# A change to a kernel

A Trainium2 kernel in raw Bass. Each change is traced through the code before it is run; then its result is given, and at the end why.

## The inputs

From the reference program:

~~~python
kernel_name = 'mk_rec_standalone_d1_rec_r8_d6fe87'
~~~

The reference program's inputs, by name, type and shape:

~~~text
r_dense_inputs: float32 [2048, 8]
r_sparse_inputs: int32 [2048, 3]
r_seq_inputs: int32 [2048, 40, 2]
r_item_inputs: int32 [2048, 2]
L0_rec_emb_sparse: float32 [3, 12500, 64]
L0_rec_emb_seq: float32 [2, 12500, 64]
L0_rec_att_W1: float32 [512, 80]
L0_rec_att_b1: float32 [80]
L0_rec_att_W2: float32 [80, 40]
L0_rec_att_b2: float32 [40]
L0_rec_att_Wf: float32 [40, 1]
L0_rec_att_bf: float32 [1]
L0_rec_bn_gamma: float32 [456]
L0_rec_bn_beta: float32 [456]
L0_rec_bn_mean: float32 [456]
L0_rec_bn_var: float32 [456]
L0_rec_ffn_W1: float32 [456, 80]
L0_rec_ffn_b1: float32 [80]
L0_rec_ffn_a1: float32 [80]
L0_rec_ffn_W2: float32 [80, 40]
L0_rec_ffn_b2: float32 [40]
L0_rec_ffn_a2: float32 [40]
L0_rec_out_W: float32 [40, 1]
L0_rec_out_b: float32 [1]
~~~

## The kernel

This version passes the check below. Parts that the changes do not touch are left out, as marked.

~~~python
from contextlib import ExitStack
import concourse.bass as bass
from concourse import mybir
F32 = mybir.dt.float32
I32 = mybir.dt.int32
BF16 = mybir.dt.bfloat16
ALU = mybir.AluOpType
ACT = mybir.ActivationFunctionType
AX = mybir.AxisListType
P = 128
MASKED = -2.0 ** 32 + 1
BN_EPS = 0.001
def build(nc, dense, sparse, seq, item, emb_sparse, emb_seq, att_w1, att_b1, att_w2, att_b2, att_wf, att_bf,
          bn_gamma, bn_beta, bn_mean, bn_var, ffn_w1, ffn_b1, ffn_a1, ffn_w2, ffn_b2, ffn_a2, out_w, out_b, identity, out):
    ROWS, L, NB = seq.shape
    V, E = emb_seq.shape[1:]
    NS, ND = sparse.shape[1], dense.shape[1]
    D = NB * E
    A1, A2 = att_w2.shape
    H1, H2 = ffn_w2.shape
    TILES = ROWS // P
    PAIRS = TILES // 2
    G = 4
    GROUPS = L // G
    N = G * P
    SEQ, NX = L * NB, L * NB + NB
    W = 2 * P
# ... lines 28 to 36 stand in the diff
    SD = L - MP
    MC = MP * P
    MK = MP * NB
    VH = V // 2
    CH = -(-VH // P)
    FULL = VH // CH
# ... lines 43 to 45 left out
    PER = 5
    AHEAD = 13
    MADE = 16
    RANGES = [(0, 13), (13, 25), (25, 37), (37, 49)]
    PIECES = len(RANGES) * NB
    SLOTS = 3
    assert FULL == P - 1 and 0 < SHORT < CH and (2 * CH) % HOTS == 0 and AHEAD + SHARE * PER + 1 == CH and RANGES[-1][1] == CH and V % 2 == 0 and MP == G - 1
    assert D == P and A2 <= UP and TILES % 2 == 0 and GROUPS % 2 == 0 and GROUPS == 10
    key_rows = nc.dram_tensor("key_rows", (2, (TILES + 1) * MK, P), F32).ap()
    seq_table = emb_seq.rearrange("n v e -> (n v) e")
    sparse_table = emb_sparse.rearrange("n v e -> (n v) e")
    USER, ITEM, DENSE = (0, D), (D, D), (2 * D, ND)
    SPARSE_A, SPARSE_B = (2 * D + ND, 2 * E), (2 * D + ND + 2 * E, (NS - 2) * E)
    CHUNKS = [USER, ITEM, DENSE, SPARSE_A, SPARSE_B]
    ctx = ExitStack()
    with ctx:
# ... lines 62 to 65 left out
        def sem(name):
            return ctx.enter_context(nc.semaphore(name))
        raw = sb("raw", [P, TILES + 1, NX], I32)
        raw_sparse = sb("raw_sparse", [P, TILES, NS], I32)
        idx_sparse = sb("idx_sparse", [P, TILES, NS], I32)
        wrap = sb("wrap", [P, NX])
        table_start = sb("table_start", [P, NX])
        idx = [sb(f"idx{h}", [P, NX], I32) for h in range(2)]
        masked = [sb(f"masked{h}", [P, L], I32) for h in range(2)]
        masked_logit = sb("masked_logit", [P, L])
        hist = sb("hist", [P, 2, L * D])
        split = [sb(f"split{n}", [P, CH, SPLITS, 2 * E], BF16) for n in range(NB)]
        spare = HOTS * NB * MC // 2
        pool = sb("pool", [P, spare + N // 2 + 2 * D])
        hot = pool[:, 0:spare].bitcast(BF16).rearrange("p (h c) -> p h c", h=HOTS)
        PIECE = RANGES[0][1] * 2 * E
        staged = [hist[:, 1, k * PIECE:(k + 1) * PIECE].rearrange("p (c e) -> p c e", e=2 * E) for k in range(SLOTS)]
        keys = [sb(f"keys{h}", [P, 2, NB * MC]) for h in range(2)]
        RB, RC = 3, NB * MC // 3
        rel = [sb(f"rel{h}", [P, RB, RC + 8], BF16) for h in range(2)]
        lane = sb("lane", [P, 1], I32)
# ... lines 87 to 91 left out
        items = sb("items", [P, 2, D])
        sparse_rows = sb("sparse_rows", [P, TILES, NS * E])
        dense_rows = sb("dense_rows", [P, TILES + 1, ND])
        dense_now = sb("dense_now", [P, 2, ND])
        ident = sb("ident", [P, P])
# ... lines 97 to 105 left out
        fw1 = sb("fw1", [P, len(CHUNKS), H1])
        fb1 = sb("fb1", [H1, 1])
        fa1 = sb("fa1", [H1, 1])
        fw2 = sb("fw2", [H1, H2])
        fb2 = sb("fb2", [H2, 1])
        fa2 = sb("fa2", [H2, 1])
        ow = sb("ow", [H2, 1])
        ob = sb("ob", [1, 1])
# ... lines 114 to 123 left out
        KEYS = (TILES + 1) * MK
# ... lines 125 to 131 left out
        logit = sb("logit", [P, L])
        neg_max = sb("neg_max", [P, 1])
        weight = sb("weight", [P, L])
# ... lines 135 to 138 left out
        part = sb("part", [H1, ROWS])
        x_sparse = pool[:, 0:2 * W].rearrange("p (k w) -> p k w", k=2)
        z1, n1, y1 = (pool[0:H1, (2 + i) * W:(3 + i) * W] for i in range(3))
        z2, n2, y2 = (pool[0:H2, (5 + i) * W:(6 + i) * W] for i in range(3))
        score = pool[0:1, 8 * W:8 * W + ROWS]
        assert 8 * W + ROWS <= spare
        turned = [ps(f"turned{s}") for s in range(2)]
        pre1 = [ps(f"pre1{s}") for s in range(2)]
        mid = ps("mid")
        sums = ps("sums")
        grown = [ps(f"grown{n}") for n in range(NB)]
        pre2, logits = mid[:, 0:N // 2], mid[:, N // 2:N // 2 + L]
        even_acc, odd_acc = sums[:, 0:D], sums[:, D:2 * D]
# ... lines 152 to 157 left out
        dense_ready = sem("dense_ready")
        ident_ready = sem("ident_ready")
        w1_ready = sem("w1_ready")
        bn_step = sem("bn_step")
        bn_ready = sem("bn_ready")
        std_ready = sem("std_ready")
# ... lines 164 to 170 stand in the diff
        fold_ready = sem("fold_ready")
        group_turned = sem("group_turned")
        group_copied = sem("group_copied")
        product_ready = sem("product_ready")
        layer1_done = sem("layer1_done")
        item_added = sem("item_added")
# ... lines 177 to 187 left out
        sum_step = sem("sum_step")
        user_step = sem("user_step")
        user_ready = sem("user_ready")
        sparse_idx_step = sem("sparse_idx_step")
        sparse_idx_ready = sem("sparse_idx_ready")
# ... lines 193 to 198 left out
        piece_ready = sem("piece_ready")
# ... lines 200 to 206 left out
        rel_ready = sem("rel_ready")
        rel_used = sem("rel_used")
        hot_ready = sem("hot_ready")
        hot_used = sem("hot_used")
        grown_done = sem("grown_done")
        picked_ready = sem("picked_ready")
        rows_turned = sem("rows_turned")
        rows_copied = sem("rows_copied")
        sparse_turned = sem("sparse_turned")
        sparse_copied = sem("sparse_copied")
        part_done = sem("part_done")
        part_ready = sem("part_ready")
        user_turned = sem("user_turned")
        user_copied = sem("user_copied")
        ffn1_done = sem("ffn1_done")
        z1_step = sem("z1_step")
        y1_ready = sem("y1_ready")
        ffn2_done = sem("ffn2_done")
        z2_ready = sem("z2_ready")
        n2_ready = sem("n2_ready")
        y2_ready = sem("y2_ready")
        score_done = sem("score_done")
        score_ready = sem("score_ready")
        def wait(eng, semaphore, count):
            eng.wait_ge(semaphore, count)
            eng.nop(nofuse=True)
        block = ctx.enter_context(nc.Block())
        @block.sync
        def _(sp):
# ... lines 236 to 238 left out
            with nc.allow_non_contiguous_dma(reason="short index rows and vectors by partition"):
                sp.dma_start(raw[:, 0, 0:SEQ], seq_t[:, 0, :]).then_inc(idx_loaded, 16)
                sp.dma_start(raw[:, 0, SEQ:NX], item_tiles[:, 0, :]).then_inc(idx_loaded, 16)
                sp.dma_start(ident[:, :], identity).then_inc(ident_ready, 16)
                sp.dma_start(raw[:, 1:TILES, 0:SEQ], seq_t[:, 1:TILES, :]).then_inc(seq_rest_loaded, 16)
                sp.dma_start(w1_raw[:, :, :], att_w1.rearrange("(c p) n -> p c n", p=P)).then_inc(att_weights_loaded, 16)
                sp.dma_start(b1[:, :], att_b1.rearrange("(p o) -> p o", o=1)).then_inc(att_weights_loaded, 16)
                sp.wait_ge(padded, 1)
                sp.dma_start(w2[:, 0:A2], att_w2).then_inc(att_weights_loaded, 16)
                for half in range(2):
                    rows = slice(UP * half, UP * half + A2)
                    sp.dma_start(b2[rows, :], att_b2.rearrange("(p o) -> p o", o=1)).then_inc(att_weights_loaded, 16)
                    sp.dma_start(wf[rows, half:half + 1], att_wf).then_inc(att_weights_loaded, 16)
                sp.dma_start(bf[:, :], att_bf.rearrange("(p o) -> p o", o=1).broadcast_to([P, 1]))\
                    .then_inc(att_weights_loaded, 16)
                sp.dma_start(dense_rows[:, 0:TILES, :], dense.rearrange("(t p) n -> p t n", p=P)).then_inc(ffn_weights_loaded, 16)
                for c, (first, k) in enumerate(CHUNKS):
                    sp.dma_start(fw1[0:k, c, :], ffn_w1[first:first + k, :]).then_inc(ffn_weights_loaded, 16)
                    for v, vector in enumerate((bn_gamma, bn_beta, bn_mean, bn_var)):
                        sp.dma_start(bn[0:k, v, c:c + 1], vector[first:first + k].rearrange("(p o) -> p o", o=1))\
                            .then_inc(ffn_weights_loaded, 16)
                for tile, vector in ((fb1, ffn_b1), (fa1, ffn_a1), (fb2, ffn_b2), (fa2, ffn_a2), (ob, out_b)):
                    sp.dma_start(tile[:, :], vector.rearrange("(p o) -> p o", o=1)).then_inc(ffn_weights_loaded, 16)
                sp.dma_start(fw2[:, :], ffn_w2).then_inc(ffn_weights_loaded, 16)
                sp.dma_start(ow[:, :], out_w).then_inc(ffn_weights_loaded, 16)
                sp.dma_start(raw[:, 1:TILES, SEQ:NX], item_tiles[:, 1:TILES, :]).then_inc(idx_rest_loaded, 16)
                sp.dma_start(raw_sparse[:, :, :], sparse_tiles).then_inc(idx_rest_loaded, 16)
            def load_keys(half, tile):
                for kind in range(2):
# ... lines 268 to 290 stand in the diff
        ATT_LOADS = 16 * 8
        FFN_LOADS = 16 * (1 + 5 * len(CHUNKS) + 7)
        @block.gpsimd
        def _(gp):
# ... lines 295 to 324 stand in the diff
            pe.wait_ge(att_weights_loaded, ATT_LOADS)
            pe.wait_ge(w1_ready, 1)
            pe.sem_inc(hot_used, HOTS)
            pe.wait_ge(keys_ready, 1)
            for kind in range(2):
                last = nc.tensor.transpose(grown[1][0:(TILES + 1) * MK, kind * P:(kind + 1) * P], key_half[:, kind, :],
                                           ident[:, :])
            last.then_inc(keys_turned, 1)
            pe.wait_ge(fold_ready, 1)
            pe.wait_ge(keys_copied, 1)
            def turn_user(tile):
                pe.wait_ge(user_ready, tile + 3)
                nc.tensor.transpose(sums[:, 2 * P:3 * P], user[:, :], ident[:, :]).then_inc(user_turned, 1)
            def part_of(tile, half):
                pe.wait_ge(user_copied, tile + 1)
                for c in (1, 2, 0):
                    k = CHUNKS[c][1]
                    last = nc.tensor.matmul(sums[0:H1, 3 * P:4 * P], fw1[0:k, c, :], x[half][0:k, c, :], start=(c == 1),
                                            stop=(c == 0))
                last.then_inc(part_done, 1)
            def grow(tile, half, first, end):
                for c in range(first, end):
                    slot = (half * CH + c) % HOTS
                    for r, (begin, _) in enumerate(RANGES):
                        if c == begin:
                            pe.wait_ge(piece_ready, NB * (r + 1))
                    pe.wait_ge(hot_ready, tile * CH + (c + 1))
                    for n in range(NB):
                        for k in range(SPLITS):
# ... lines 354 to 359 stand in the diff
                def turn_group(g):
                    pe.wait_ge(group_landed[half][g], 16 * NB * (1 if g == LAST else G) * (pair + 1))
                    for j in range(1 if g == LAST else G):
                        step = g * G + j
                        done = nc.tensor.transpose(turned[g % 2][:, j * P:(j + 1) * P],
                                                   hist[:, half, step * D:(step + 1) * D], ident[:, :])
                    if g == LAST:
                        pe.wait_ge(picked_ready, tile + 1)
                        for n in range(NB):
                            done = nc.tensor.matmul(turned[g % 2][n * E:(n + 1) * E, P:N], fold[:, :], picked[:, n, :],
                                                    start=True, stop=True)
                    done.then_inc(group_turned, 1)
                def turn_rows():
                    for j in range(MP):
                        last = nc.tensor.transpose(turned[0][:, j * P:(j + 1) * P], hist_t[:, LAST % 2, (j + 1) * P:(j + 2) * P],
                                                   ident[:, :])
                    last.then_inc(rows_turned, 1)
                def layer1(g):
                    pe.wait_ge(group_copied, base + (g + 1))
                    nc.tensor.matmul(pre1[g % 2][0:A1, :], w1_hist[:, :], hist_t[:, g % 2, :], start=True, stop=False)
                    pe.wait_ge(product_ready, base + (g + 1))
                    nc.tensor.matmul(pre1[g % 2][0:A1, :], w1_prod, prod_t[:, g % 2, :], start=False, stop=True)\
                        .then_inc(layer1_done, 1)
                def layer2(g):
                    pe.wait_ge(hidden1_ready, base + (g + 1))
                    for k in range(2):
                        last = nc.tensor.matmul(pre2[UP * k:UP * (k + 1), :], w2[:, :],
                                                hidden1[:, g % 2, k * N // 2:(k + 1) * N // 2], start=True, stop=True)
                    last.then_inc(layer2_done, 1)
                def logits_of(g):
                    pe.wait_ge(hidden2_ready, base + (g + 1))
                    for j in range(2):
                        last = nc.tensor.matmul(logits[:, g * G + 2 * j:g * G + 2 * j + 2],
                                                hidden2[:, j * P:(j + 1) * P], wf[:, :], start=True, stop=True)
                    return last
                pe.wait_ge(items_landed[half], 16 * NB * (pair + 1))
                pe.wait_ge(dense_ready, tile + 1)
                if not first:
                    pe.wait_ge(softmax_step, tile * 2 - 1)
                nc.tensor.transpose(mid[:, 0:P], items[:, half, :], ident[:, :])
                nc.tensor.transpose(mid[0:ND, P:2 * P], dense_now[:, half, :], ident[:, :]).then_inc(item_turned, 1)
                if not first:
# ... lines 402 to 404 left out
                nc.tensor.matmul(mid[0:A1, 0:P], w1_item[:, :], item_t[:, :], start=True, stop=True).then_inc(item_part_done, 1)
                for g in range(GROUPS):
                    if g < SHARE:
                        at, to, other = AHEAD + g * PER, tile, half
                        ends = [at + 2, at + 4, CH if g == SHARE - 1 else at + PER]
                    elif g > SHARE and not last:
                        at, to, other = (g - SHARE - 1) * PER, tile + 1, 1 - half
# ... lines 412 to 417 stand in the diff
                    layer1(g)
                    grow(to, other, ends[0], ends[1])
                    if g >= 2:
                        logits_of(g - 2)
                    if g == 0:
                        pe.wait_ge(item_part_ready, tile + 1)
                    if g >= 1:
                        layer2(g - 1)
                    if not first and g == len(ROWS_AT):
                        turn_user(tile - 1)
                    if not first and g == len(ROWS_AT) + 1:
                        part_of(tile - 1, 1 - half)
                    grow(to, other, ends[1], ends[2])
                turn_rows()
                logits_of(LAST - 1)
                layer2(LAST)
                if not last:
                    grow(tile + 1, 1 - half, 2 * PER, AHEAD)
                logits_of(LAST).then_inc(logits_done, 1)
            for half in range(2):
                body(half, half, 0, half == 0, False)
            with pe.Fori(1, PAIRS - 1) as pair:
                for half in range(2):
# ... lines 441 to 478 stand in the diff
                if p == USER_AT + 1:
                    part_of(TILES - 1, 1)
            ffn2(PAIRS - 1)
            output(PAIRS - 1)
        @block.scalar
        def _(act):
            act.sem_inc(rows_copied, 1)
            def relate(half):
                return nc.scalar.activation(rel[half][:, :, 0:RC], keys[half][:, 0, :].rearrange("p (a b) -> p a b", a=RB),
                                            ACT.Identity, bias=lane_key[:, :])
            def load_piece(q):
                n, (first, end), k = q % NB, RANGES[q // NB], q % SLOTS
                body = emb_seq[n, 0:2 * FULL * CH, :].rearrange("(p c) e -> p (c e)", c=2 * CH)
                act.dma_start(staged[k][0:112, 0:end - first, :], body[0:112, first * 2 * E:end * 2 * E]).then_inc(piece_landed[k], 16)
                act.dma_start(staged[k][112:FULL, 0:end - first, :], body[112:FULL, first * 2 * E:end * 2 * E])\
                    .then_inc(piece_landed[k], 16)
                held = min(end, SHORT) - first
                if held > 0:
                    tail = emb_seq[n, 2 * (FULL * CH + first):2 * (FULL * CH + first + held), :].rearrange("c e -> (c e)").unsqueeze(0)
                    act.dma_start(staged[k][FULL:P, 0:held, :], tail).then_inc(piece_landed[k], 16)
            landed = [0] * SLOTS
            def split_high(q):
                n, (first, end), k = q % NB, RANGES[q // NB], q % SLOTS
                landed[k] += 16 * (3 if first < SHORT else 2)
                act.wait_ge(piece_landed[k], landed[k])
                nc.scalar.copy(split[n][:, first:end, 0, :], staged[k][:, 0:end - first, :]).then_inc(high_ready, 1)
            def split_middle(q):
                n, (first, end), k = q % NB, RANGES[q // NB], q % SLOTS
                act.wait_ge(rest_ready, q + 1)
                nc.scalar.copy(split[n][:, first:end, 1, :], staged[k][:, 0:end - first, :]).then_inc(middle_ready, 1)
                if q + SLOTS < PIECES:
                    act.wait_ge(piece_ready, q + 1)
                    load_piece(q + SLOTS)
            def load_keys(half, tile):
                for kind in range(2):
                    rows = key_rows[kind, tile * MK:(tile + 1) * MK, :].rearrange("m b -> (m b)")
                    act.dma_start(keys[half][:, kind, :], rows.unsqueeze(0).broadcast_to([P, MK * P]))\
# ... lines 516 to 519 left out
            for q in range(PIECES):
# ... lines 521 to 523 left out
                if q == 3:
                    act.wait_ge(keys_turned, 1)
                    nc.scalar.copy(key_t[:, :, :], grown[1][0:(TILES + 1) * MK, 0:2 * P].rearrange("r (k b) -> r k b", k=2))\
# ... lines 527 to 533 left out
                if q == 5:
                    act.wait_ge(lanes_ready, 1)
                    act.wait_ge(keys_landed[0], 32)
                    relate(0).then_inc(rel_ready, 1)
            split_middle(PIECES - 1)
            act.wait_ge(ffn_weights_loaded, FFN_LOADS)
            act.wait_ge(padded, 1)
            nc.scalar.activation(std[:, :], bn[:, 3, :], ACT.Sqrt, bias=eps[:, :]).then_inc(std_ready, 1)
            act.wait_ge(bn_ready, 1)
            def normalised(to, c, region):
                k = CHUNKS[c][1]
                return nc.scalar.activation(to, region, ACT.Identity, scale=bn_scale[0:k, c:c + 1],
                                            bias=bn_shift[0:k, c:c + 1])
            def final_user(tile, half):
                act.wait_ge(user_turned, tile + 1)
                normalised(x[half][:, 0, :], 0, sums[:, 2 * P:3 * P]).then_inc(user_copied, 1)
            def final_part(tile):
                wait(act, part_done, tile + 1)
                nc.scalar.activation(part[:, bass.ds(tile * P, P)], sums[0:H1, 3 * P:4 * P], ACT.Identity, bias=fb1[:, :])\
                    .then_inc(part_ready, 1)
            def weigh(tile):
                act.preload_act_table(ACT.Exp)
                act.wait_ge(max_ready, tile + 1)
# ... lines 557 to 562 stand in the diff
                    act.wait_ge(group_turned, base + (g + 1))
                    nc.scalar.copy(hist_t[:, slot, :], turned[slot][:, :]).then_inc(group_copied, 1)
                def sigmoid1(g, slot):
                    act.wait_ge(item_added, base + (g + 1))
                    nc.scalar.activation(hidden1[:, slot, :], pre1[slot][0:A1, :], ACT.Sigmoid).then_inc(hidden1_ready, 1)
                def sigmoid2(g):
                    act.wait_ge(layer2_done, base + (g + 1))
                    nc.scalar.activation(hidden2[:, :], pre2[:, :], ACT.Sigmoid, bias=b2[:, :])\
                        .then_inc(hidden2_ready, 1)
                act.wait_ge(item_turned, tile + 1)
                nc.scalar.copy(item_t[:, :], mid[:, 0:P])
                normalised(x[half][:, 1, :], 1, mid[:, 0:P])
                normalised(x[half][0:ND, 2, :], 2, mid[0:ND, P:2 * P]).then_inc(item_copied, 1)
                copy_group(0, 0)
                act.wait_ge(item_part_done, tile + 1)
                nc.scalar.activation(item_part[:, :], mid[0:A1, 0:P], ACT.Identity, bias=b1[:, :]).then_inc(item_part_ready, 1)
# ... lines 579 to 584 stand in the diff
                        weigh(tile - 1)
                    sigmoid1(g, g % 2)
                    if not first and g == len(ROWS_AT):
                        final_user(tile - 1, 1 - half)
                    if not first and g == len(ROWS_AT) + 1:
                        final_part(tile - 1)
                    if g == 3 and not last:
                        act.wait_ge(keys_landed[1 - half], 32 * (pair + (1 + half)))
                        act.wait_ge(rel_used, tile + 1)
                        relate(1 - half).then_inc(rel_ready, 1)
                act.wait_ge(rows_turned, tile + 1)
                nc.scalar.copy(hist[:, half, SD * D:L * D], turned[0][:, 0:MC]).then_inc(rows_copied, 1)
                sigmoid2(LAST - 1)
                sigmoid2(LAST)
            for half in range(2):
                body(half, half, 0, half == 0, False)
            with act.Fori(1, PAIRS - 1) as pair:
                for half in range(2):
                    body(pair * 2 + half, half, pair, False, False)
# ... lines 604 to 624 stand in the diff
                    final_user(TILES - 1, 1)
                if p == USER_AT + 1:
                    final_part(TILES - 1)
            add_bias2(PAIRS - 1)
            score_of(PAIRS - 1)
        @block.vector
        def _(dve):
# ... lines 632 to 639 left out
            nc.vector.memset(raw[:, TILES, :], 0)
            nc.vector.memset(dense_rows[:, TILES, :], 0.0)
            dve.sem_inc(user_ready, 2)
            dve.sem_inc(sum_step, 2 * L)
            nc.vector.memset(masked_logit[:, :], MASKED)
            nc.vector.memset(eps[:, :], BN_EPS)
            for n in range(NB):
                last = nc.vector.memset(table_start[:, n:NX:NB], float(n * V))
            last.then_inc(padded, 1)
            dve.wait_ge(padded, 1)
            def row_numbers(tile, half):
                before = tile * 3
                nc.vector.tensor_scalar(wrap[:, :], raw[:, tile, :], 0.0, float(V), ALU.is_lt, ALU.mult).then_inc(idx_step, 1)
                dve.wait_ge(idx_step, before + 1)
                nc.vector.tensor_tensor(wrap[:, :], wrap[:, :], raw[:, tile, :], ALU.add).then_inc(idx_step, 1)
# ... lines 655 to 657 left out
                nc.vector.tensor_tensor(idx[half][:, :], wrap[:, :], table_start[:, :], ALU.add).then_inc(idx_ready, 1)
                nc.vector.tensor_scalar(masked[half][:, :].rearrange("p (g j k) -> p g j k", j=2, k=2),
                                        raw[:, tile, 0:SEQ:NB].rearrange("p (g k j) -> p g j k", k=2, j=2),
# ... lines 661 to 665 left out
            def rest(q):
                n, (first, end), k = q % NB, RANGES[q // NB], q % SLOTS
                dve.wait_ge(high_ready, q + 1)
                whole = staged[k][:, 0:end - first, :]
                nc.vector.tensor_tensor(whole, whole, split[n][:, first:end, 0, :], ALU.subtract).then_inc(rest_ready, 1)
            def low(q):
                n, (first, end), k = q % NB, RANGES[q // NB], q % SLOTS
                dve.wait_ge(middle_ready, q + 1)
                nc.vector.tensor_tensor(split[n][:, first:end, 2, :], staged[k][:, 0:end - first, :], split[n][:, first:end, 1, :],
                                        ALU.subtract).then_inc(piece_ready, 1)
            def heat(tile, half, first, end):
                for c in range(first, end):
                    slot = (half * CH + c) % HOTS
                    dve.wait_ge(hot_used, tile * CH + (c + 1))
                    last = nc.vector.tensor_scalar(hot[:, slot, :], rel[half][:, :, 0:RC], float(c), None, ALU.is_equal)
                    last.then_inc(hot_ready, 1)
# ... lines 682 to 692 left out
            nc.vector.tensor_scalar(lane_key[:, :], lane[:, :], -float(CH), None, ALU.mult).then_inc(lanes_ready, 1)
            dve.wait_ge(ident_ready, 16)
            nc.vector.tensor_tensor(fold[:, :], ident[:, 0:E], ident[:, E:2 * E], ALU.add).then_inc(fold_ready, 1)
# ... lines 696 to 709 left out
            for k, of in ((0, pair_of), (1, odd_of)):
                for t in range(TILES + 1):
                    last = nc.vector.tensor_copy(by_table[k][:, t, :, :], of[:, t, :].rearrange("p (j n) -> p j n", n=NB))
            last.then_inc(keys_ready, 1)
            for q in range(2, PIECES):
                rest(q)
                low(q - 1)
                if q == 6:
                    dve.wait_ge(rel_ready, 1)
# ... lines 719 to 727 left out
            settled(nc.vector.tensor_scalar(v, bn[:, 3, :], BN_EPS, None, ALU.add))
            dve.wait_ge(std_ready, 1)
            settled(nc.vector.reciprocal(r, std[:, :]))
            settled(nc.vector.tensor_tensor(t, r, r, ALU.mult))
            settled(nc.vector.tensor_tensor(t, t, v, ALU.mult))
            settled(nc.vector.tensor_scalar(t, t, -0.5, 1.5, ALU.mult, ALU.add))
            settled(nc.vector.tensor_tensor(r, r, t, ALU.mult))
            settled(nc.vector.tensor_tensor(bn_scale[:, :], bn[:, 0, :], r, ALU.mult))
            settled(nc.vector.tensor_tensor(t, bn[:, 2, :], bn_scale[:, :], ALU.mult))
            nc.vector.tensor_tensor(bn_shift[:, :], bn[:, 1, :], t, ALU.subtract).then_inc(bn_ready, 1)
            def sparse_numbers():
                nc.vector.tensor_scalar(wrap_sparse[:, :, :], raw_sparse[:, :, :], 0.0, float(V), ALU.is_lt, ALU.mult)\
                    .then_inc(sparse_idx_step, 1)
                dve.wait_ge(sparse_idx_step, 1)
                nc.vector.tensor_tensor(wrap_sparse[:, :, :], wrap_sparse[:, :, :], raw_sparse[:, :, :], ALU.add)\
# ... lines 743 to 747 left out
                for n in range(NS):
                    last = nc.vector.tensor_scalar(idx_sparse[:, :, n], wrap_sparse[:, :, n], float(n * V), None, ALU.add)
                last.then_inc(sparse_idx_ready, 1)
            nc.vector.tensor_copy(dense_now[:, 0, :], dense_rows[:, 0, :]).then_inc(dense_ready, 1)
            def add_group(tile, half, g):
                before = tile * L + 2 * L
                for k in range(G):
                    row = hist[:, half, (g * G + k) * D:(g * G + k + 1) * D]
                    column = g * G + k // 2 + 2 * (k % 2)
                    by = weight[:, column:column + 1]
                    acc = odd_acc if k % 2 else even_acc
                    if g == 0 and k < 2:
                        nc.vector.tensor_scalar(acc, row, by, None, ALU.mult).then_inc(sum_step, 1)
                    else:
                        dve.wait_ge(sum_step, before + (g * G + k - 1))
                        nc.vector.scalar_tensor_tensor(acc, row, by, acc, ALU.mult, ALU.add).then_inc(sum_step, 1)
            def user_row(tile):
                dve.wait_ge(sum_step, tile * L + 3 * L)
                nc.vector.tensor_scalar(odd_sum[:, :], odd_acc, inv_total[:, :], None, ALU.mult).then_inc(user_step, 1)
                dve.wait_ge(user_step, tile + 1)
                nc.vector.scalar_tensor_tensor(user[:, :], even_acc, inv_total[:, :], odd_sum[:, :], ALU.mult, ALU.add)\
                    .then_inc(user_ready, 1)
            def add_rows(tile, half, step):
                if step == 0:
                    wait(dve, weights_ready, tile + 1)
                    nc.vector.reciprocal(inv_total[:, :], total[:, :])
                for g in ROWS_AT[step]:
                    if g == LAST:
                        dve.wait_ge(rows_copied, tile + 1)
# ... lines 777 to 782 stand in the diff
                    dve.wait_ge(group_copied, base + (g + 1))
                    nc.vector.tensor_tensor(prod_t[:, slot, :].rearrange("p (l b) -> p l b", b=P),
                                            turned[slot][:, :].rearrange("p (l b) -> p l b", b=P),
                                            item_t[:, :].unsqueeze(1).broadcast_to([P, G, P]), ALU.mult)\
                        .then_inc(product_ready, 1)
                def add_item(g, slot):
                    dve.wait_ge(layer1_done, base + (g + 1))
                    columns = pre1[slot][0:A1, :].rearrange("p (l b) -> p l b", b=P)
                    nc.vector.tensor_tensor(columns, columns, item_part[:, :].unsqueeze(1).broadcast_to([A1, G, P]),
                                            ALU.add).then_inc(item_added, 1)
                def pick():
                    dve.wait_ge(hot_used, tile * CH + (CH + HOTS))
                    for n in range(NB):
                        last = nc.vector.scalar_tensor_tensor(picked[:, n, :], keys[half][:, 1, n * MC:(n + 1) * MC],
                                                              upper[:, :], grown[n][:, 0:MC], ALU.is_equal, ALU.mult)
                    last.then_inc(picked_ready, 1)
                row_numbers(tile + 1, 1 - half)
                nc.vector.tensor_copy(dense_now[:, 1 - half, :], dense_rows[:, tile + 1, :]).then_inc(dense_ready, 1)
                wait(dve, item_copied, tile + 1)
                product(0, 0)
                for g in range(GROUPS):
                    if g < SHARE:
                        first_hot, to, other = MADE + g * PER, tile, half
                        ends = [min(CH, first_hot + 3), min(CH, first_hot + PER)]
                        first_hot = min(CH, first_hot)
                    elif last:
                        first_hot, to, other, ends = 0, tile, half, [0, 0]
                    elif g == SHARE:
                        first_hot, to, other, ends = 0, tile + 1, 1 - half, [0, 4]
# ... lines 812 to 823 stand in the diff
                    add_item(g, g % 2)
                    heat(to, other, ends[0], ends[1])
                    if not first and g < len(ROWS_AT):
                        add_rows(tile - 1, 1 - half, g)
                    if first and g == 1:
                        sparse_numbers()
                if not last:
                    heat(tile + 1, 1 - half, 14, MADE)
                dve.wait_ge(logits_done, tile + 1)
                nc.vector.tensor_scalar(logit[:, :], logits, bf[:, :], None, ALU.add).then_inc(softmax_step, 1)
                wait(dve, softmax_step, tile * 2 + 1)
# ... lines 835 to 837 left out
            heat(0, 0, AHEAD, MADE)
            dve.wait_ge(idx_rest_loaded, 32)
            for half in range(2):
                body(half, half, 0, half == 0, False)
            with dve.Fori(1, PAIRS - 1) as pair:
                for half in range(2):
# ... lines 844 to 868 stand in the diff
INPUTS = ["r_dense_inputs", "r_sparse_inputs", "r_seq_inputs", "r_item_inputs", "L0_rec_emb_sparse", "L0_rec_emb_seq",
          "L0_rec_att_W1", "L0_rec_att_b1", "L0_rec_att_W2", "L0_rec_att_b2", "L0_rec_att_Wf", "L0_rec_att_bf",
          "L0_rec_bn_gamma", "L0_rec_bn_beta", "L0_rec_bn_mean", "L0_rec_bn_var", "L0_rec_ffn_W1", "L0_rec_ffn_b1",
          "L0_rec_ffn_a1", "L0_rec_ffn_W2", "L0_rec_ffn_b2", "L0_rec_ffn_a2", "L0_rec_out_W", "L0_rec_out_b"]
def kernel(**inputs):
    import numpy as _np
# ... lines 875 to 885 left out
    rows = inputs["r_dense_inputs"].shape[0]
    args.append(nc.dram_tensor("out_0_dram", (rows, 1), _mybir.dt.float32, kind="ExternalOutput").ap())
# ... lines 888 to 890 left out
~~~

## The check

Each version is built for the chip and then run in the instruction-level simulator with its race detector on. The run must end, and the outputs must be finite and agree with the reference within bounds. A version can fail by a data race, a semaphore race, a deadlock, NaN or inf, wrong values, a read of memory that it has not written, or a refusal by the build. The simulator fills memory that was never written with NaN and refuses most reads of bytes that still belong to an earlier tile. The race detector takes semaphore waits and drains, with what follows from them, as order. Queue order serves between TensorE's matmuls and transposes, except in the row-tile case below; on another engine it does not order a compute instruction's write after an earlier compute instruction's read, whatever the distance. It also counts as data races, when nothing orders them, two engines on one PSUM bank and 32-partition quadrant, reads included; two matmuls from different row tiles of one tiling mode into one bank and quadrant; and two Pool instructions in which different Q7 cores both read or both write the same 16 partitions, the cores being counted from each operand's start partition. A wait on an engine's compute instruction covers its earlier compute instructions. Most reads of SBUF or PSUM bytes last written under another tensor's name are refused, padding included.

## Change 1, to the kernel above

~~~diff
--- before.py
+++ after.py
@@ -28,9 +28,9 @@
     SHARE = 7
     ROWS_AT = ((0, 1, 2, 3, 4), (5, 6, 7, 8, 9))
     PACE = 5
-    USER_AT = 2
-    FETCHED = 10
-    LANES = P // TILES
+    USER_AT = 6
+    FETCHED = 20
+    SOONER = 5
     UP = 64
     MP = 3
     LAST = GROUPS - 1
@@ -164,7 +164,7 @@
         idx_ready = sem("idx_ready")
         idx_step = sem("idx_step")
         items_landed = [sem(f"items_landed{h}") for h in range(2)]
-        sparse_fetched = [sem(f"sparse_fetched{p}") for p in range(2)]
+        sparse_fetched = [sem(f"sparse_fetched{p}") for p in range(-(-FETCHED // (2 * NS)))]
         sparse_landed = [sem(f"sparse_landed{p}") for p in range(PAIRS)]
         group_landed = [[sem(f"group{g}_landed{h}") for g in range(GROUPS)] for h in range(2)]
         lane_numbered = sem("lane_numbered")
@@ -268,23 +268,26 @@
                     rows = key_rows[kind, bass.ds(tile * MK, MK), :].rearrange("m b -> (m b)")
                     sp.dma_start(keys[half][:, kind, :], rows.unsqueeze(0).broadcast_to([P, MK * P]))\
                         .then_inc(keys_landed[half], 16)
-            taken = [sp.alloc_register(f"row_number{i}") for i in range(FETCHED)]
+            taken = [sp.alloc_register(f"row_number{i}") for i in range(2 * NS)]
             halves = sparse_table.rearrange("v (h e) -> v h e", h=2)
-            def fetch_rows(first, end):
-                for lane in range(first, end):
-                    sp.load(taken, idx_sparse[lane:lane + 1, :, :].rearrange("p t n -> p (t n)")[:, 0:FETCHED])
-                    for i in range(FETCHED):
+            lanes = [(first, lane) for first in range(0, FETCHED, 2 * NS) for lane in range(P)]
+            def fetch_rows(stage):
+                for first, lane in lanes[stage * len(lanes) // TILES:(stage + 1) * len(lanes) // TILES]:
+                    count = min(2 * NS, FETCHED - first)
+                    numbers = idx_sparse[lane:lane + 1, :, :].rearrange("p t n -> p (t n)")
+                    sp.load(taken[0:count], numbers[:, first:first + count])
+                    for i in range(count):
                         row = sp.snap(taken[i], min_val=0, max_val=NS * V - 1)
-                        tile, n = i // NS, i % NS
+                        tile, n = (first + i) // NS, i % NS
                         sp.dma_start(sparse_rows[lane:lane + 1, tile, n * E:(n + 1) * E].rearrange("p (h e) -> p h e", h=2),
                                      halves[bass.ds(row, 1), :, :]).then_inc(sparse_fetched[tile // 2], 16)
             sp.wait_ge(sparse_idx_ready, 1)
-            fetch_rows(0, LANES)
+            fetch_rows(0)
             for tile in range(TILES - 1):
                 sp.wait_ge(picked_ready, tile + 1)
                 if tile + 2 < TILES:
                     load_keys(tile % 2, tile + 2)
-                fetch_rows((tile + 1) * LANES, (tile + 2) * LANES)
+                fetch_rows(tile + 1)
             sp.wait_ge(score_ready, PAIRS)
             sp.dma_start(out.rearrange("r o -> o r"), score[:, :]).then_inc(stored, 16)
             sp.wait_ge(stored, 16)
@@ -295,30 +298,34 @@
             def gather(rows, table, index, landed):
                 gp.indirect_dma_start(rows, None, table, bass.IndirectOffsetOnAxis(ap=index, axis=0)).then_inc(landed, 16)
             gp.iota(lane[:, :], [[0, 1]], base=0, channel_multiplier=1).then_inc(lane_numbered, 1)
-            with gp.Fori(0, PAIRS) as pair:
-                for half in range(2):
-                    tile = pair * 2 + half
-                    wait(gp, idx_ready, tile + 1)
-                    wait(gp, sum_step, tile * L + PACE * G)
-                    if half == 1:
-                        wait(gp, piece_ready, PIECES)
-                    for n in range(NB):
-                        gather(items[:, half, n * E:(n + 1) * E], seq_table, idx[half][:, SEQ + n:SEQ + n + 1],
-                               items_landed[half])
-                    for g in range(GROUPS):
-                        if g == PACE:
-                            wait(gp, user_ready, tile + 1)
-                        for k in range(NB if g == LAST else G * NB):
-                            c = g * G * NB + k
-                            gather(hist[:, half, c * E:(c + 1) * E], seq_table, idx[half][:, c:c + 1],
-                                   group_landed[half][g])
-            gp.wait_ge(sparse_idx_ready, 1)
-            for tile in range(TILES):
-                for n in range(NS):
-                    if tile * NS + n < FETCHED:
-                        continue
+            def gather_tile(tile, half):
+                wait(gp, idx_ready, tile + 1)
+                wait(gp, sum_step, tile * L + PACE * G)
+                if half == 1:
+                    wait(gp, piece_ready, PIECES)
+                for n in range(NB):
+                    gather(items[:, half, n * E:(n + 1) * E], seq_table, idx[half][:, SEQ + n:SEQ + n + 1],
+                           items_landed[half])
+                for g in range(GROUPS):
+                    if g == PACE:
+                        wait(gp, user_ready, tile + 1)
+                    for k in range(NB if g == LAST else G * NB):
+                        c = g * G * NB + k
+                        gather(hist[:, half, c * E:(c + 1) * E], seq_table, idx[half][:, c:c + 1],
+                               group_landed[half][g])
+            def gather_sparse(first, end):
+                for number in range(max(first * 2 * NS, FETCHED), end * 2 * NS):
+                    tile, n = number // NS, number % NS
                     gather(sparse_rows[:, tile, n * E:(n + 1) * E], sparse_table, idx_sparse[:, tile, n:n + 1],
                            sparse_landed[tile // 2])
+            with gp.Fori(0, PAIRS - 1) as pair:
+                for half in range(2):
+                    gather_tile(pair * 2 + half, half)
+            gather_tile(TILES - 2, 0)
+            gp.wait_ge(sparse_idx_ready, 1)
+            gather_sparse(0, SOONER)
+            gather_tile(TILES - 1, 1)
+            gather_sparse(SOONER, PAIRS)
         @block.tensor
         def _(pe):
             pe.wait_ge(ident_ready, 16)
@@ -354,6 +361,47 @@
                             last = nc.tensor.matmul(grown[n][:, 0:MC], split[n][:, c, k, :], hot[:, slot, n * MC:(n + 1) * MC],
                                                     start=(c == 0 and k == 0), stop=(c == CH - 1 and k == SPLITS - 1))
                     last.then_inc(hot_used, 1)
+            def turn_sparse(p):
+                fetched = min(max(FETCHED - 2 * NS * p, 0), 2 * NS)
+                if fetched > 0:
+                    pe.wait_ge(sparse_fetched[p], 16 * P * fetched)
+                if fetched < 2 * NS:
+                    pe.wait_ge(sparse_landed[p], 16 * (2 * NS - fetched))
+                for h in range(2):
+                    rows = sparse_rows[:, 2 * p + h, :]
+                    nc.tensor.transpose(grown[0][:, h * P:(h + 1) * P], rows[:, 0:2 * E], ident[:, :])
+                    last = nc.tensor.transpose(grown[0][0:SPARSE_B[1], W + h * P:W + (h + 1) * P], rows[:, 2 * E:NS * E],
+                                               ident[:, :])
+                last.then_inc(sparse_turned, 1)
+            def ffn1(p):
+                pe.wait_ge(sparse_copied, p + 1)
+                nc.tensor.matmul(grown[1][0:H1, 0:W], fw1[:, 3, :], x_sparse[:, 0, :], start=True, stop=False)
+                nc.tensor.matmul(grown[1][0:H1, 0:W], fw1[0:SPARSE_B[1], 4, :], x_sparse[0:SPARSE_B[1], 1, :], start=False,
+                                 stop=True).then_inc(ffn1_done, 1)
+            def ffn2(p):
+                pe.wait_ge(y1_ready, p + 1)
+                if 0 < p < SOONER:
+                    pe.wait_ge(score_ready, p)
+                to = sums if p < SOONER else mid
+                nc.tensor.matmul(to[0:H2, 0:W], fw2[:, :], y1[:, :], start=True, stop=True).then_inc(ffn2_done, 1)
+            def output(p):
+                pe.wait_ge(y2_ready, p + 1)
+                if p > 0:
+                    pe.wait_ge(score_ready, p)
+                to = sums[0:1, W:2 * W] if p < SOONER else pre1[1][0:1, 0:W]
+                nc.tensor.matmul(to, ow[:, :], y2[:, :], start=True, stop=True).then_inc(score_done, 1)
+            def sooner_rounds():
+                pe.wait_ge(part_ready, TILES - 1)
+                pe.wait_ge(picked_ready, TILES)
+                for p in range(SOONER):
+                    turn_sparse(p)
+                    if p > 0:
+                        ffn2(p - 1)
+                    ffn1(p)
+                    if p > 0:
+                        output(p - 1)
+                ffn2(SOONER - 1)
+                output(SOONER - 1)
             grow(0, 0, 0, AHEAD)
             def body(tile, half, pair, first, last):
                 base = tile * GROUPS
@@ -412,6 +460,8 @@
                         ends = [at + 2, at + 4, at + PER]
                     else:
                         at, to, other, ends = 0, tile, half, [0, 0, 0]
+                    if last and g == SHARE:
+                        sooner_rounds()
                     if g < LAST:
                         turn_group(g + 1)
                     grow(to, other, at, ends[0])
@@ -441,38 +491,13 @@
                     body(pair * 2 + half, half, pair, False, False)
             for half in range(2):
                 body(TILES - 2 + half, half, PAIRS - 1, False, half == 1)
-            def turn_sparse(p):
-                fetched = min(max(FETCHED - 2 * NS * p, 0), 2 * NS)
-                if fetched > 0:
-                    pe.wait_ge(sparse_fetched[p], 16 * P * fetched)
-                if fetched < 2 * NS:
-                    pe.wait_ge(sparse_landed[p], 16 * (2 * NS - fetched))
-                for h in range(2):
-                    rows = sparse_rows[:, 2 * p + h, :]
-                    nc.tensor.transpose(turned[1][:, h * P:(h + 1) * P], rows[:, 0:2 * E], ident[:, :])
-                    last = nc.tensor.transpose(turned[1][0:SPARSE_B[1], W + h * P:W + (h + 1) * P], rows[:, 2 * E:NS * E],
-                                               ident[:, :])
-                last.then_inc(sparse_turned, 1)
-            def ffn1(p):
-                pe.wait_ge(sparse_copied, p + 1)
-                nc.tensor.matmul(pre1[0][0:H1, 0:W], fw1[:, 3, :], x_sparse[:, 0, :], start=True, stop=False)
-                nc.tensor.matmul(pre1[0][0:H1, 0:W], fw1[0:SPARSE_B[1], 4, :], x_sparse[0:SPARSE_B[1], 1, :], start=False,
-                                 stop=True).then_inc(ffn1_done, 1)
-            def ffn2(p):
-                pe.wait_ge(y1_ready, p + 1)
-                nc.tensor.matmul(pre2[0:H2, 0:W], fw2[:, :], y1[:, :], start=True, stop=True).then_inc(ffn2_done, 1)
-            def output(p):
-                pe.wait_ge(y2_ready, p + 1)
-                if p > 0:
-                    pe.wait_ge(score_ready, p)
-                nc.tensor.matmul(pre1[1][0:1, 0:W], ow[:, :], y2[:, :], start=True, stop=True).then_inc(score_done, 1)
             pe.wait_ge(softmax_step, TILES * 2)
-            for p in range(PAIRS):
+            for p in range(SOONER, PAIRS):
                 turn_sparse(p)
-                if p > 0:
+                if p > SOONER:
                     ffn2(p - 1)
                 ffn1(p)
-                if p > 0:
+                if p > SOONER:
                     output(p - 1)
                 if p == USER_AT:
                     turn_user(TILES - 1)
@@ -557,6 +582,26 @@
                 nc.scalar.activation(weight[:, :], logit[:, :], ACT.Exp, bias=neg_max[:, :], accum_out=total[:, :])\
                     .then_inc(weights_ready, 1)
                 act.preload_act_table(ACT.Sigmoid)
+            def copy_sparse(p):
+                act.wait_ge(sparse_turned, p + 1)
+                k = SPARSE_B[1]
+                normalised(x_sparse[:, 0, :], 3, grown[0][:, 0:W])
+                normalised(x_sparse[0:k, 1, :], 4, grown[0][0:k, W:2 * W]).then_inc(sparse_copied, 1)
+            def add_bias2(p):
+                act.wait_ge(ffn2_done, p + 1)
+                nc.scalar.activation(z2[:, :], (sums if p < SOONER else mid)[0:H2, 0:W], ACT.Identity, bias=fb2[:, :]).then_inc(z2_ready, 1)
+            def score_of(p):
+                act.wait_ge(score_done, p + 1)
+                nc.scalar.activation(score[:, p * W:(p + 1) * W], sums[0:1, W:2 * W] if p < SOONER else pre1[1][0:1, 0:W], ACT.Sigmoid, bias=ob[:, :])\
+                    .then_inc(score_ready, 1)
+            def sooner_rounds():
+                for p in range(SOONER):
+                    copy_sparse(p)
+                    if p > 0:
+                        add_bias2(p - 1)
+                        score_of(p - 1)
+                add_bias2(SOONER - 1)
+                score_of(SOONER - 1)
             def body(tile, half, pair, first, last):
                 base = tile * GROUPS
                 def copy_group(g, slot):
@@ -579,6 +624,8 @@
                 for g in range(GROUPS):
                     if g >= 2:
                         sigmoid2(g - 2)
+                    if last and g == SHARE:
+                        sooner_rounds()
                     if g < LAST:
                         copy_group(g + 1, (g + 1) % 2)
                     if not first and g == 0:
@@ -604,21 +651,9 @@
             for half in range(2):
                 body(TILES - 2 + half, half, PAIRS - 1, False, half == 1)
             weigh(TILES - 1)
-            def copy_sparse(p):
-                act.wait_ge(sparse_turned, p + 1)
-                k = SPARSE_B[1]
-                normalised(x_sparse[:, 0, :], 3, turned[1][:, 0:W])
-                normalised(x_sparse[0:k, 1, :], 4, turned[1][0:k, W:2 * W]).then_inc(sparse_copied, 1)
-            def add_bias2(p):
-                act.wait_ge(ffn2_done, p + 1)
-                nc.scalar.activation(z2[:, :], pre2[0:H2, 0:W], ACT.Identity, bias=fb2[:, :]).then_inc(z2_ready, 1)
-            def score_of(p):
-                act.wait_ge(score_done, p + 1)
-                nc.scalar.activation(score[:, p * W:(p + 1) * W], pre1[1][0:1, 0:W], ACT.Sigmoid, bias=ob[:, :])\
-                    .then_inc(score_ready, 1)
-            for p in range(PAIRS):
+            for p in range(SOONER, PAIRS):
                 copy_sparse(p)
-                if p > 0:
+                if p > SOONER:
                     add_bias2(p - 1)
                     score_of(p - 1)
                 if p == USER_AT:
@@ -777,6 +812,25 @@
                     add_group(tile, half, g)
                 if step == len(ROWS_AT) - 1:
                     user_row(tile)
+            def prelu1(p):
+                dve.wait_ge(ffn1_done, p + 1)
+                dve.wait_ge(part_ready, 2 * p + 2)
+                nc.vector.tensor_tensor(z1[:, :], grown[1][0:H1, 0:W], part[:, p * W:(p + 1) * W], ALU.add).then_inc(z1_step, 1)
+                dve.wait_ge(z1_step, 2 * p + 1)
+                nc.vector.tensor_scalar(n1[:, :], z1[:, :], 0.0, fa1[:, :], ALU.min, ALU.mult).then_inc(z1_step, 1)
+                dve.wait_ge(z1_step, 2 * p + 2)
+                nc.vector.scalar_tensor_tensor(y1[:, :], z1[:, :], 0.0, n1[:, :], ALU.max, ALU.add).then_inc(y1_ready, 1)
+            def prelu2(p):
+                dve.wait_ge(z2_ready, p + 1)
+                nc.vector.tensor_scalar(n2[:, :], z2[:, :], 0.0, fa2[:, :], ALU.min, ALU.mult).then_inc(n2_ready, 1)
+                dve.wait_ge(n2_ready, p + 1)
+                nc.vector.scalar_tensor_tensor(y2[:, :], z2[:, :], 0.0, n2[:, :], ALU.max, ALU.add).then_inc(y2_ready, 1)
+            def sooner_rounds():
+                for p in range(SOONER):
+                    if p > 0:
+                        prelu2(p - 1)
+                    prelu1(p)
+                prelu2(SOONER - 1)
             def body(tile, half, pair, first, last):
                 base = tile * GROUPS
                 def product(g, slot):
@@ -812,12 +866,14 @@
                     else:
                         first_hot, to, other = 4 + (g - SHARE - 1) * 5, tile + 1, 1 - half
                         ends = [first_hot + 3, first_hot + 5]
+                    if last and g == SHARE:
+                        pick()
+                        sooner_rounds()
                     if g < LAST:
                         product(g + 1, (g + 1) % 2)
-                    if g == SHARE:
+                    if g == SHARE and not last:
                         pick()
-                        if not last:
-                            dve.wait_ge(rel_ready, tile + 2)
+                        dve.wait_ge(rel_ready, tile + 2)
                     heat(to, other, first_hot, ends[0])
                     if g == 0:
                         wait(dve, item_part_ready, tile + 1)
@@ -844,25 +900,12 @@
                     body(pair * 2 + half, half, pair, False, False)
             for half in range(2):
                 body(TILES - 2 + half, half, PAIRS - 1, False, half == 1)
-            def prelu1(p):
-                dve.wait_ge(ffn1_done, p + 1)
-                dve.wait_ge(part_ready, 2 * p + 2)
-                nc.vector.tensor_tensor(z1[:, :], pre1[0][0:H1, 0:W], part[:, p * W:(p + 1) * W], ALU.add).then_inc(z1_step, 1)
-                dve.wait_ge(z1_step, 2 * p + 1)
-                nc.vector.tensor_scalar(n1[:, :], z1[:, :], 0.0, fa1[:, :], ALU.min, ALU.mult).then_inc(z1_step, 1)
-                dve.wait_ge(z1_step, 2 * p + 2)
-                nc.vector.scalar_tensor_tensor(y1[:, :], z1[:, :], 0.0, n1[:, :], ALU.max, ALU.add).then_inc(y1_ready, 1)
-            def prelu2(p):
-                dve.wait_ge(z2_ready, p + 1)
-                nc.vector.tensor_scalar(n2[:, :], z2[:, :], 0.0, fa2[:, :], ALU.min, ALU.mult).then_inc(n2_ready, 1)
-                dve.wait_ge(n2_ready, p + 1)
-                nc.vector.scalar_tensor_tensor(y2[:, :], z2[:, :], 0.0, n2[:, :], ALU.max, ALU.add).then_inc(y2_ready, 1)
             for step in range(len(ROWS_AT)):
                 add_rows(TILES - 1, 1, step)
                 if step > 0:
-                    prelu2(step - 1)
-                prelu1(step)
-            for p in range(len(ROWS_AT), PAIRS):
+                    prelu2(SOONER + step - 1)
+                prelu1(SOONER + step)
+            for p in range(SOONER + len(ROWS_AT), PAIRS):
                 prelu2(p - 1)
                 prelu1(p)
             prelu2(PAIRS - 1)
~~~

### Trace

1. The hunks, in order.
 - Constants: `USER_AT` 6, `FETCHED` 20, new `SOONER` 5; `LANES` goes.
 - `sparse_fetched` becomes a list of ceil(20/(2·NS)) semaphores.
 - SP: registers `taken` shrink to 2·NS; `fetch_rows(stage)` walks (first, lane) pairs.
 - Pool: `gather_tile` and `gather_sparse`. The loop runs PAIRS-1 trips, then tile TILES-2, sparse pairs 0..4, tile TILES-1 and the remaining pairs.
 - PE: the FFN helpers move up and use `grown[0]`, `grown[1]`, and `sums` or `mid`/`pre1[1]`; `sooner_rounds` runs at g == 7 of the last tile; the tail starts at p = 5.
 - ACT: same helpers, same place.
 - DVE: same, with `pick()` moved ahead of `product(8)` on the last tile.

2. Shapes. `D == P` with `fold` adding `ident[:, 0:E]` and `ident[:, E:2 * E]` gives E = 64, NB = 2. `SPARSE_B` has (NS-2)·64 rows on at most 128 partitions, so NS is 3 or 4. The printed kernel lines give TILES only as `ROWS // P`, not as a number. The tail needs p = 6 and p = 7 (`USER_AT + 1`), so PAIRS must be at least 8. `(TILES + 1) * MK` rows with MK = 6 must fit 128 partitions, so TILES is at most 20. TILES = 16, PAIRS = 8 is used below (old `LANES` = 128//16 = 8 fits it).

3. SP fetches: are all 20·128 rows fetched once, with indices in range? For NS = 4, firsts are 0, 8, 16 with counts 8, 8, 4; `lanes` has 384 pairs, 24 per stage, and stage 15 ends at 384. For NS = 3, firsts are 0, 6, 12, 18, the last count 2, 512 pairs, 32 per stage. The largest semaphore index is 19//4//2 = 2 of 3, or 19//3//2 = 3 of 4. Registers fall from 10 to 8 or 6. PE waits `16 * P * fetched`: 16384, 16384, 8192 for NS = 4, equal to the increments, and the old p = 0 wait had the same top. The last stage follows `picked_ready` 15, which tile 14 supplies, so it does not need the last tile. `sp.wait_ge(sparse_idx_ready, 1)` still precedes the first load.

4. Pool: is a gather lost or doubled? `gather_sparse(0, 5)` covers 20..39 and `gather_sparse(5, 8)` 40..63 for NS = 4. Pair 2 has fetched = 4 and waits 64 on `sparse_landed[2]`; numbers 20..23 are exactly four gathers. For NS = 3, pair 3 has fetched = 2, waits 64, and numbers 20..23 supply four. Tiles 0..13 run in the loop, then 14 and 15, with unchanged waits. Pairs 0..4 are issued before tile 15's gathers and need nothing from the last tile, so PE's early wait is satisfiable.

5. Entry to the early rounds: can three engines meet at g = 7? PE finishes g = 6, whose `grow` ends at CH. It needs `product(6)`, hidden values of earlier groups and all heats; DVE makes the last heat at g = 6 (46..49). DVE then runs `pick()`, waiting for `hot_used` CH·15+CH+HOTS, which PE's g = 6 completes. ACT at g = 7 runs `sigmoid2(5)`, which waits for `layer2(5)` from PE's g = 6. PE waits `part_ready` 15, made by `final_part(14)` at g = 3, and `picked_ready` 16. `product(8)` and `copy_group(8)` come after the rounds on their engines, as `turn_group(8)` does on PE. No cycle arises here.

6. Round handshakes by hand.
 - p = 0: PE `turn_sparse(0)`; ACT `copy_sparse(0)`; PE `ffn1(0)`; DVE `prelu1(0)`.
 - p = 1: PE `turn_sparse(1)`, then `ffn2(0)` on `y1_ready` 1, `ffn1(1)` on `sparse_copied` 2, `output(0)` on `y2_ready` 1. ACT `copy_sparse(1)`, `add_bias2(0)`, `score_of(0)`. DVE `prelu2(0)`, `prelu1(1)`.
 - p = 2: `ffn2(1)` waits `score_ready` 1, given by `score_of(0)`.
 - p = 4 repeats this; then `ffn2(4)` waits `score_ready` 4 and `output(4)` does too. Each wait is met by an earlier item in the other lists.

7. Does `x_sparse`, `z1` or `score` in `pool` overwrite live `hot`? They alias it. PE consumed every `hot` slot before `hot_used` completed, and `pick()` waits for that before DVE writes `z1`. ACT writes only after `sparse_turned`, which follows PE's `picked_ready` wait. `assert 8 * W + ROWS <= spare` keeps them clear of the tail part of `pool`. The tensor is one name, `pool`, and all rows read were written before.

8. PSUM `grown`. `pick()` reads both banks last, and `pe.wait_ge(picked_ready, TILES)` precedes `turn_sparse(0)`. `turn_sparse(p+1)` over ACT's read of `grown[0]`: `ffn1(p)` waited for `sparse_copied` p+1. `ffn1(p+1)` over DVE's read of `grown[1]`: `ffn2(p)` before it waited for `y1_ready` p+1. The Trainium skill says a start matmul clears bits of the whole bank; no open group remains in these banks.

9. PSUM `sums`, now shared by two outputs. Earlier users: `user_row(14)` on DVE is covered by `turn_user`'s `user_ready`, `final_user` and `final_part` by `part_ready` 15. In the rounds, could `ffn2(p)` write while `score_of(p-1)` reads the same bank and quadrant? `if 0 < p < SOONER: pe.wait_ge(score_ready, p)` stops it. `output(p)` follows `y2_ready`, hence `add_bias2(p)`. Afterwards DVE's `add_group` for tile 15 writes `sums`, with ACT's `score_of(4)` the last reader: `weights_ready` 16 from `weigh(15)` is later on ACT, so the wait covers it. The Trainium skill makes any two engines in one bank and quadrant a collision; these are separated.

10. Same-engine reuse in SBUF. `z1` of round p+1 follows `ffn1_done` p+2, issued after `ffn2(p)` saw `y1_ready`; `n1` follows it. `y1` is rewritten after `ffn2(p)` completes on PE by the same wait. `z2` and `n2`: `ffn2(p+1)` comes after `output(p)`, which waited for `y2_ready` p+1. `y2`: `z2_ready` p+2 implies `output(p)` is over. ACT rewrites `x_sparse` after `sparse_turned` p+2, issued behind `ffn1(p)`.

11. Tail. p = 5: `ffn2(5)` goes to `mid` after `softmax_step` 32 and `hidden2_ready`, so old readers are gone; `output(5)` goes to `pre1[1]`, past `sigmoid1(9)` through `layer2(LAST)`. `ffn2(6)` over `add_bias2(5)`'s read of `mid`: `output(5)` precedes it and waited for `y2_ready` 6. DVE runs `add_rows` step 0, `prelu1(5)`, step 1 with `user_row`, `prelu2(5)`, `prelu1(6)`. PE at p = 6 turns the user after `output(5)`; `user_ready` 18 is already on its way. At p = 7, `output(6)` needs `prelu2(6)`, which DVE issues before `prelu1(7)`; then `part_of(15)` and `final_part(15)` give `part_ready` 16, which `prelu1(7)` wants. `turn_user` touches `sums` only after DVE's accumulations end. The tail closes with `score_ready` 8.

12. Weights and names. PE reads `fw2` and `ow` early: `y1_ready` and `y2_ready` descend from ACT's wait `ffn_weights_loaded`. `normalised` is defined ahead of `copy_sparse`, and `bn_ready` is waited there. `last` in each `body` stays the parameter, since helpers bind their own local. Operands keep engine legality: one PSUM input per DVE instruction in `prelu1`, fp32 throughout. No SBUF buffer is added; semaphores grow by one or two.

13. Forecast. No fault was found. The riskiest new access is `ffn2(p)` writing `sums` beside ACT's `score_of(p-1)` read; the `score_ready` wait closes it. What remains open is hidden pool aliases. A pass is expected.

Verdict before the run: it passes the check (chance of passing: 87 in 100).

### Result

The version passed the check. It also gave the right result on a Trainium2 chip.

## Why change 1 passed

A near version failed with a data race:

~~~text
PsumBankConflict: PSUM bank conflict (core 0): DVE READ(grown0) and the earlier PE WRITE(grown0) both use PSUM bank 6, partitions 0-31, and nothing orders them: the earlier instruction is PE instruction #6416 and engine DVE is only synchronized with PE instructions through #6412.
Prior Instruction I-22949 :  PE Matmult out=[dt.float32@grown0_set+384:[[512, 64], [1, 128]]] in=[dt.float32@ident_set:[[128, 128], [1, 128]], dt.float32@sparse_rows_set+320:[[3072, 128], [1, 64]]] start_tensor_calc=True stop_tensor_calc=True is_transpose=True tile_size=(128, 64) tile_position=(0, 0)  update:S[sparse_turned]++1
[cut]
~~~

From that version to this one:

~~~diff
--- before.py
+++ after.py
@@ -393,4 +393,5 @@
             def sooner_rounds():
                 pe.wait_ge(part_ready, TILES - 1)
+                pe.wait_ge(picked_ready, TILES)
                 for p in range(SOONER):
                     turn_sparse(p)
~~~

The weakest place is the reuse of `grown[0]`. On the last tile `pick()` on DVE reads `grown[n][:, 0:MC]`, and the early rounds then have `turn_sparse(0)` on PE transpose into the same bank. PE's own queue orders its writes among themselves but not against DVE's read. The line that does so is `pe.wait_ge(picked_ready, TILES)` at the head of PE's `sooner_rounds`.

The near version lacks exactly that line. Its message names the write: transpose I-22949, PE #6416, which increments `sparse_turned`. Source offset 320 is row 1 plus 128 columns, so it is the last transpose of pair 0. The DVE read of `grown0` is likely `pick()`, the only printed one. DVE was synchronized with PE only through #6412, likely the last matmul signalling `hot_used`; four transposes follow it.

The deciding rule, two engines in one PSUM bank and quadrant unordered, comes from the message and from the Trainium skill's PSUM page, which calls it a hardware error.

The wait can be met because DVE runs `pick()` before `sooner_rounds()` and before `product(8)`, whose group PE turns only after the rounds. Before the change, sparse transposes went to `turned[1]`, after `pe.wait_ge(softmax_step, TILES * 2)`. The near version was not run on a chip as far as shown.

The trace in hindsight. Step 8 decided it: `pe.wait_ge(picked_ready, TILES)` precedes `turn_sparse(0)`, and that is the line the near version lacks. Step 5 showed the wait can be met. Step 13 called the `sums` handshake the riskiest access, while the near failure was in `grown[0]`, closed earlier in step 8. Step 2 assumed TILES = 16 and left NS as 3 or 4. The message settles both: 64 source columns give NS = 3, and 3072 = 16·3·64. The NS = 3 counts in steps 3 and 4 therefore apply: 512 pairs, 32 per stage, and a wait of 64 for pair 3. The pass settles the doubt in step 13 about hidden aliases for this check.

To carry over. When work is moved earlier into PSUM banks that another engine still reads, check that the first new TensorE write waits for that engine's last read. Check also that this read is issued before anything that depends on the moved work.
